# A change to a kernel

A Trainium2 kernel in raw Bass. Each change is traced through the code before it is run; then its result is given, and at the end why.

## The inputs

From the reference program:

~~~python
kernel_name = 'mk_flamingo_gated_d2_seqx_r4_67c017'
~~~

The reference program's inputs, by name, type and shape:

~~~text
x: float32 [4, 512, 512]
ctx_512: float32 [4, 512, 128]
g_xattn: float32 [2]
g_ffn: float32 [2]
L0_xattn_Wq: float32 [2048, 512]
L0_xattn_w_kc_q: float32 [16, 128, 384]
L0_xattn_w_kc_kv: float32 [16, 128, 128]
L0_xattn_W_qr: float32 [16, 384, 64]
L0_xattn_W_kr: float32 [16, 128, 64]
L0_xattn_Wo: float32 [512, 2048]
L0_ffn_lut: float32 [16]
L0_ffn_gate_idx: int32 [1376, 512]
L0_ffn_up_idx: int32 [1376, 512]
L0_ffn_down_idx: int32 [512, 1376]
L1_xattn_Wq: float32 [128, 128]
L1_xattn_Wk: float32 [128, 128]
L1_xattn_gamma_raw: float32 []
L1_ffn_gate_w: float32 [64, 512]
L1_ffn_w_gate: float32 [64, 512, 256]
L1_ffn_w_up: float32 [64, 512, 256]
L1_ffn_w_down: float32 [64, 256, 512]
~~~

## The kernel

This version passes the check below. Parts that the changes do not touch are left out, as marked.

~~~python
from contextlib import ExitStack
import numpy as np
import concourse.bass as bass
from concourse import mybir
ALU = mybir.AluOpType
ACT = mybir.ActivationFunctionType
F32 = mybir.dt.float32
F32R = mybir.dt.float32r
BF16 = mybir.dt.bfloat16
I32 = mybir.dt.int32
U32 = mybir.dt.uint32
AX = mybir.AxisListType.X
P = 128
BATCH, SEQ, DIM = 4, 512, 512
T = BATCH * SEQ
TILES = T // P
KT = DIM // P
SEQ_T = SEQ // P
HEADS, HK, D_C, D_CQ, ROT = 16, 128, 128, 384, 64
QT = D_CQ // P
UNITS = HEADS * BATCH
# ... lines 22 to 29 left out
TOP = int(SEQ * 0.3)
# ... lines 31 to 38 left out
def need(eng, sem, n):
    if isinstance(n, int) and n <= 0:
        return
    eng.wait_ge(sem, n)
# ... lines 43 to 57 left out
    def sb(name, shape, dt=F32):
        return stack.enter_context(nc.sbuf_tensor(name, shape, dt))
# ... lines 60 to 81 left out
def phase_prepare(nc, a, x_sb, xT, kvT, kv, ident, g):
    with ExitStack() as stack:
        sb, banks, sem = scoped(nc, stack)
# ... lines 85 to 95 left out
        affo = sb("affo", [P, 2, SEQ])
# ... lines 97 to 108 left out
        ktab = flat[:, 3 * T:3 * T + 2 * SEQ].rearrange("p (c t) -> p c t", c=2)
        ttab = flat[:, 3 * T + 2 * SEQ:3 * T + 3 * SEQ].rearrange("p (i d) -> p i d", d=D_C)
        stab = flat[:, 3 * T + 3 * SEQ:4 * T].rearrange("p (i d) -> p i d", d=D_C)
# ... lines 112 to 137 left out
        def _(sp):
# ... lines 139 to 143 left out
            for dst, src in ((ttab, a["ttab"]), (stab, a["stab"]),
                             (tok, a["ctx"].rearrange("(i p) d -> p i d", p=P))):
# ... lines 146 to 150 left out
            for b in range(BATCH):
                sp.dma_start(x_sb[:, b * SEQ_T:(b + 1) * SEQ_T, :],
                             a["x"][b * SEQ:(b + 1) * SEQ, :].rearrange("(i p) d -> p i d", p=P))\
# ... lines 154 to 175 left out
        def _(pe):
            pe.wait_ge(s_ctx, 48)
            for n in range(BATCH):
                for m, w in enumerate((wqa, wka)):
# ... lines 180 to 182 left out
                    pe.matmul(ps[4 + k % 4][:, :], w[:, :], ctxT[:, n * SEQ:(n + 1) * SEQ], start=True, stop=True)\
                        .then_inc(s_qk, 1)
            pe.wait_ge(s_qkc, 2 * BATCH)
            for n in range(BATCH):
                pe.wait_ge(s_win[n], 64)
                for h in range(n * GROUP, (n + 1) * GROUP):
# ... lines 189 to 199 left out
                    pe.matmul(ps[4 + j][:, :], qaT[:, h * P:(h + 1) * P], kaT[:, n * SEQ:(n + 1) * SEQ],
# ... lines 201 to 210 left out
        def _(act):
# ... lines 212 to 216 left out
            for k in range(2 * BATCH):
                act.wait_ge(s_qk, k + 1)
                n, dst = k // 2, (qaT, kaT)[k % 2]
                act.activation(dst[:, n * SEQ:(n + 1) * SEQ], ps[4 + k % 4][:, :], ACT.Copy).then_inc(s_qkc, 1)
            act.wait_ge(s_gate, 64)
            act.activation(g["th"][:, 0:4], g["raw"][:, 0:4], ACT.Tanh).then_inc(s_tanh, 1)
            act.activation(g["th"][:, 4:5], g["raw"][:, 4:5], ACT.Tanh, scale=0.5).then_inc(s_tanh, 1)
            act.wait_ge(s_tanh, 2)
            for n in range(BATCH):
                for h in range(n * GROUP, (n + 1) * GROUP):
                    act.wait_ge(s_fold, 2 * h + 1)
                    act.activation(w1[:, h, :], ps[2 * (h % 2)][:, 0:D_CQ], ACT.Copy).then_inc(s_foldc, 1)
                    act.wait_ge(s_fold, 2 * h + 2)
                    act.activation(w2[:, h, :], ps[2 * (h % 2) + 1][:, :], ACT.Copy, scale=g["th"][:, 0:1])\
                        .then_inc(s_foldc, 1)
                    act.wait_ge(s_aff, h + 1)
                    if h >= 2:
                        act.wait_ge(s_affo[h % 2], 16 * (h // 2))
                    act.activation(affo[:, h % 2, :], ps[4 + h % 2][:, :], ACT.Copy).then_inc(s_affc, 1)
                for t in range(n * SEQ_T, (n + 1) * SEQ_T):
                    act.wait_ge(s_tr, t + 1)
                    act.activation(xT[:, :, t * P:(t + 1) * P],
                                   ps[6 + t % 2][:, :].rearrange("p (k c) -> p k c", k=KT), ACT.Copy)\
                        .then_inc(s_out, 1)
        @block.vector
        def _(dve):
            dve.wait_ge(s_ctx, 48)
            dve.wait_ge(s_kvT, 48)
            for b in range(BATCH):
                c = slice(b * SEQ, (b + 1) * SEQ)
                dve.tensor_tensor(straight[:, c], ctxT[:, c], ktab[:, 0, :], ALU.mult)
                ins = dve.tensor_tensor(swapped[:, c], swapped[:, c], ktab[:, 1, :], ALU.mult)
            ins.then_inc(s_rope, 1)
            dve.wait_ge(s_rope, 1)
            dve.tensor_tensor(swapped[:, :], straight[:, :], swapped[:, :], ALU.add).then_inc(s_rope, 1)
            dve.wait_ge(s_rope, 2)
            dve.tensor_copy(kvT[:, 0, :], swapped[:, :]).then_inc(s_rope, 1)
            dve.wait_ge(s_rope, 3)
            dve.tensor_tensor(kvT[:, 1, :], swapped[:, :], kvT[:, 0, :], ALU.subtract).then_inc(s_rope, 1)
            H = D_C // 2
            dve.wait_ge(s_kv, 48)
            for b in range(BATCH):
                r = slice(b * SEQ_T, (b + 1) * SEQ_T)
                dve.tensor_tensor(kv[:, r, :], tok[:, r, :], ttab, ALU.mult)
                dve.tensor_tensor(tmp[:, r, 0:H], tok[:, r, H:], stab[:, :, 0:H], ALU.mult)
                ins = dve.tensor_tensor(tmp[:, r, H:], tok[:, r, 0:H], stab[:, :, H:], ALU.mult)
            ins.then_inc(s_rope, 1)
            dve.wait_ge(s_rope, 5)
            dve.tensor_tensor(kv[:, :, :], kv[:, :, :], tmp, ALU.add).then_inc(s_rope, 1)
            ch = Chain(dve, s_ch)
            for b in range(BATCH):
                dve.wait_ge(s_x[b], 16)
                lo = b * SEQ_T
                norm_stats(dve, ch, [x_sb[:, lo + j, :] for j in range(SEQ_T)], stats[:, lo:lo + SEQ_T, :],
                           mv[:, lo:lo + SEQ_T, :], ve[:, lo:lo + SEQ_T]).then_inc(s_var, 1)
                dve.wait_ge(s_rstd, b + 1)
                if b == 0:
                    dve.wait_ge(s_rope, 6)
                for t in range(lo, lo + SEQ_T):
                    if t >= 4:
                        dve.wait_ge(s_tr, t - 3)
                    dve.tensor_scalar(xn[:, t % 4, :], x_sb[:, t, :], mv[:, t, 0:1], rstd[:, t:t + 1],
                                      ALU.subtract, ALU.mult).then_inc(s_xn, 1)
            ch = Chain(dve, s_gsm)
            dve.wait_ge(s_tanh, 2)
            ch.link(dve.tensor_scalar(g["tmp"][:, 0:1], g["th"][:, 4:5], 0.5, 0.5, ALU.mult, ALU.add))
            ch.link(dve.tensor_scalar(g["tmp"][:, 1:2], g["tmp"][:, 0:1], -1.0, 1.0, ALU.mult, ALU.add))
            ch.add(dve.tensor_tensor(g["mix"][:, 0:1], g["tmp"][:, 1:2], g["th"][:, 1:2], ALU.mult))
            ch.link(dve.tensor_tensor(g["tmp"][:, 2:3], g["tmp"][:, 0:1], g["th"][:, 1:2], ALU.mult))
            ch.add(dve.tensor_scalar(g["mix"][:, 1:2], g["tmp"][:, 2:3], 0.25, None, ALU.mult))
def phase_attention(nc, a, x_sb, xT, kvT, kv, ident, g):
    with ExitStack() as stack:
        sb, banks, sem = scoped(nc, stack)
        rot = sb("rot", [P, 2 * QT, SEQ])
        wq = sb("wq", [P, KT, HK])
        wc_raw = sb("wc_raw", [P, 4 * P])
        w2_raw = sb("w2_raw", [P, DIM])
        wc = sb("wc", [P, 2, 4 * P], F32R)
        w1 = sb("w1", [P, D_CQ])
        w2 = sb("w2", [P, 2, DIM], F32R)
        qT = sb("qT", [P, 2, SEQ], F32R)
        prod = sb("prod", [P, 6, SEQ])
        qrot = sb("qrot", [P, QT, SEQ])
# ... lines 300 to 305 stand in the diff
        rsum = sb("rsum", [P, 2, SEQ_T])
        aff = sb("affin", [P, SEQ])
        left = sb("left", [P, SEQ])
        tanh = sb("tanh", [P, SEQ])
        kept = sb("kept", [P, SEQ])
        top8 = sb("top8", [P, 8])
        idx = sb("idx", [P, LUT_CHUNK], I32)
        pick = sb("pick", [P, PICKS, LUT_CHUNK])
        wsum = sb("wsum", [P, LUT_CHUNK])
        ps_q, = banks("ps_q", 1)
        ps_r = banks("ps_r", 2)
        ps_s = banks("ps_s", 2)
        ps_t = banks("ps_t", 3)
        out_bank = (ps_t[2], ps_t[0], ps_t[1], ps_q)
        names = """rot_in
            wq_in wc_in w1_in w2_in aff_in idx_in
            q_full ab_full cc_full qp_full s_full t_full ctx_full o_full
# ... lines 323 to 329 stand in the diff
        SHARES = (((0, 0), (0, 6)), ((0, 1), (6, 10)), ((1, 2), (10, 11))), \
                 (((2, 4), (11, 15)), ((4, 7), (15, 19)), ((7, 7), (19, 21))), \
                 (((7, 9), (21, 25)), ((9, 12), (25, 29)), ((12, 12), (29, 31))), \
                 (((12, 14), (31, 35)), ((14, 16), (35, 39)), ((16, 16), (39, 2 * ROUNDS + 3)))
        def loop(eng, body):
            body(0)
            with eng.Fori(1, HEADS - 1) as i:
                body(i)
            body(HEADS - 1)
        @block.sync
        def _(sp):
            def load(dst, src, h, what):
                sp.dma_start(dst, src[bass.ds(h, 1), :, :].rearrange("o p n -> p (o n)"))\
                    .then_inc(s[what], 16)
            wq_f = wq[:, :, :].rearrange("p k n -> p (k n)")
            def weights(h):
                need(sp, s["q_full"], h * 4)
                load(wq_f, a["wq"], h, "wq_in")
                need(sp, s["wc_hi"], h)
                need(sp, s["wc_lo"], h)
                load(wc_raw[:, :], a["wc"], h, "wc_in")
                if isinstance(h, int) and h == 0:
                    sp.dma_start(rot[:, :, :], a["rot"]).then_inc(s["rot_in"], 16)
                need(sp, s["w2_hi"], h)
                need(sp, s["w2_lo"], h)
                load(w2_raw[:, :], a["w2"], h, "w2_in")
                need(sp, s["qp_full"], h * 4)
                load(w1[:, :], a["w1"], h, "w1_in")
                need(sp, s["picked"], h * LUT)
                load(idx[:, :], a["idx"], h, "idx_in")
                need(sp, s["kept_made"], h)
                need(sp, s["tanh_done"], h)
                load(aff[:, :], a["aff"], h, "aff_in")
            def body(h):
                weights(h)
            loop(sp, body)
        @block.gpsimd
        def _(pool):
            def ab_add(u):
                pool.wait_ge(s["b_mul"], u + 1)
                need(pool, s["qp_full"], u)
                for t in range(2):
                    pool.tensor_tensor(qrot[:, t, :], prod[:, 2 * t, :], prod[:, 2 * t + 1, :], ALU.add)\
                        .then_inc(s["ab_add"], 1)
            def c_add(u):
                pool.wait_ge(s["cc_mul"], u + 1)
                pool.tensor_tensor(qrot[:, 2, :], prod[:, 4, :], prod[:, 5, :], ALU.add).then_inc(s["c_add"], 1)
            def pick_add(h, k):
                pool.wait_ge(s["picked"], h * LUT + k + 1)
                if k == 0:
                    need(pool, s["w_out"], h * 16)
                    stand(pool)
                    pool.tensor_copy(wsum[:, :], pick[:, 0, :]).then_inc(s["pick_added"], 1)
                else:
                    pool.wait_ge(s["pick_added"], h * LUT + k)
                    pool.tensor_tensor(wsum[:, :], wsum[:, :], pick[:, k % PICKS, :], ALU.add)\
                        .then_inc(s["pick_added"], 1)
            def low_part(w, raw, name, h):
# ... lines 388 to 393 stand in the diff
            def body(h):
                for b in range(BATCH):
                    u = h * 4 + b
                    if b == 1:
                        low_part(w2, w2_raw, "w2", h)
# ... lines 399 to 405 stand in the diff
                        c_add(u + 1)
# ... lines 407 to 412 stand in the diff
                act.wait_ge(s["q_full"], u + 1)
                need(act, s["cc_full"], u * 2)
                act.activation(qT[:, 0, :], ps_q[:, :], ACT.Copy).then_inc(s["q_evac"], 1)
            def evac_qp(u):
                act.wait_ge(s["qp_full"], u + 1)
                act.activation(qp[:, 0, :], ps_q[:, :], ACT.Copy).then_inc(s["qp_evac"], 1)
            def exps(u, b, js):
                for j in js:
                    act.wait_ge(s["max_done"], u * 4 + j + 1)
                    if j == 0:
                        need(act, s["t_full"], u * 4 - 4)
                    act.activation(attn[:, b % 2, j, :], ps_s[j % 2][:, :], ACT.Exp, bias=nmax[:, b % 2, j:j + 1],
                                   accum_out=esum[:, b % 2, j:j + 1]).then_inc(s["exp_done"], 1)
            def evac_back(u):
                for j in range(SEQ_T):
                    act.wait_ge(s["t_full"], u * 4 + j + 1)
                    if j == 0:
                        need(act, s["ctx_full"], u)
                    act.activation(attnT[:, :, j * P:(j + 1) * P],
                                   ps_t[j % 3][:, :].rearrange("p (l c) -> p l c", l=SEQ_T), ACT.Copy)\
                        .then_inc(s["t_evac"], 1)
# ... lines 434 to 439 stand in the diff
                act.dma_start(a["kept"][bass.ds(h, 1), :, :].rearrange("o p n -> p (o n)"), kept[:, :])\
                    .then_inc(s["aff_out"], 16)
                act.wait_ge(s["pick_added"], h * LUT + LUT)
                act.dma_start(a["lutw"][:, bass.ds(h * LUT_CHUNK, LUT_CHUNK)], wsum[:, :])\
                    .then_inc(s["w_out"], 16)
            def high_part(w, raw, name, h, last_read, n):
                act.wait_ge(s[name + "_in"], h * 16 + 16)
                need(act, s[last_read], n)
                act.activation(w[:, 0, :], raw[:, :], ACT.Copy).then_inc(s[name + "_hi"], 1)
            high_part(wc, wc_raw, "wc", 0, "cc_full", 0)
            evac_q(0)
            def body(h):
                for b in range(BATCH):
                    u = h * 4 + b
                    first = isinstance(h, int) and u == 0
                    last = isinstance(h, int) and u == UNITS - 1
                    if b == 1:
                        high_part(w2, w2_raw, "w2", h, "o_full", h * 16)
                    if b == 3 and not last:
                        high_part(wc, wc_raw, "wc", h + 1, "cc_full", h * 8 + 8)
                    if not first:
                        evac_back(u - 1)
                    evac_qp(u)
                    if not first:
                        evac_ctx(u - 1)
                    exps(u, b, (0, 1))
                    if not last:
                        evac_q(u + 1)
                    exps(u, b, (2, 3))
                    if b == 1:
                        act.wait_ge(s["aff_in"], h * 16 + 16)
                        need(act, s["kept_made"], h)
                        act.activation(tanh[:, :], aff[:, :], ACT.Tanh, scale=0.5 * AFF_SCALE)\
                            .then_inc(s["tanh_done"], 1)
                    if b == 3:
                        store(h)
            loop(act, body)
            evac_back(UNITS - 1)
            evac_ctx(UNITS - 1)
            act.wait_ge(s["aff_out"], 16 * HEADS)
            act.wait_ge(s["w_out"], 16 * HEADS)
        @block.tensor
        def _(pe):
            def q_heads(u, b, h):
                if b == 0:
                    pe.wait_ge(s["wq_in"], h * 16 + 16)
                need(pe, s["qp_evac"], u)
                for k in range(KT):
                    mm = pe.matmul(ps_q[:, :], wq[:, k, :], xT[:, k, b * SEQ:(b + 1) * SEQ],
                                   start=(k == 0), stop=(k == KT - 1))
                mm.then_inc(s["q_full"], 1)
            def latent(u, b, h, which, rs=(0, 1)):
                if which == 0 and 0 in rs:
                    if b == 0:
                        pe.wait_ge(s["wc_hi"], h + 1)
                        pe.wait_ge(s["wc_lo"], h + 1)
                    pe.wait_ge(s["q_evac"], u + 1)
                    need(pe, s["cc_mul"], u)
                for r in rs:
                    if which == 1:
                        pe.wait_ge(s["a_mul" if r == 0 else "b_mul"], u + 1)
                    c = (2 * which + r) * P
                    low = (lambda: pe.wait_ge(s["q_lo"], u + 1)) if which == 0 and r == 0 else None
                    mm = split_product(pe, ps_r[r][:, :], (wc[:, 0, c:c + P], wc[:, 1, c:c + P]),
                                       (qT[:, 0, :], qT[:, 1, :]), True, True, low)
                    mm.then_inc(s["ab_full" if which == 0 else "cc_full"], 1)
            def query(u, b, h):
                if b == 0:
                    pe.wait_ge(s["w1_in"], h * 16 + 16)
                need(pe, s["o_add"], u * 4 - 4)
                for t in range(QT):
                    if t < 2:
                        pe.wait_ge(s["ab_add"], u * 2 + t + 1)
                    else:
                        pe.wait_ge(s["c_add"], u + 1)
                    mm = pe.matmul(ps_q[:, :], w1[:, t * P:(t + 1) * P], qrot[:, t, :],
                                   start=(t == 0), stop=(t == QT - 1))
                mm.then_inc(s["qp_full"], 1)
            def scores(u, b, j):
                if j == 0:
                    pe.wait_ge(s["qp_lo"], u + 1)
                need(pe, s["exp_done"], u * 4 + j - 1)
                q, k = slice(j * P, (j + 1) * P), slice(b * SEQ, (b + 1) * SEQ)
                split_product(pe, ps_s[j % 2][:, :], (qp[:, 0, q], qp[:, 1, q]), (kvT[:, 0, k], kvT[:, 1, k]),
                              True, True).then_inc(s["s_full"], 1)
            def turn(u, b, j):
                pe.wait_ge(s["exp_done"], u * 4 + j + 1)
                if j < 3:
                    need(pe, s["o_add"], u * 4 - 4 + (2, 3, 1)[j])
                else:
                    pe.wait_ge(s["t_evac"], u * 4 + 1)
                for l in range(SEQ_T):
                    tr = pe.transpose(ps_t[j % 3][:, l * P:(l + 1) * P], attn[:, b % 2, j, l * P:(l + 1) * P],
                                      ident[:, :])
                tr.then_inc(s["t_full"], 1)
            def context(u, b):
                pe.wait_ge(s["t_evac"], u * 4 + 4)
                for l in range(SEQ_T):
                    mm = pe.matmul(ps_t[1][:, :], kv[:, b * SEQ_T + l, :], attnT[:, l, :],
                                   start=(l == 0), stop=(l == SEQ_T - 1))
                mm.then_inc(s["ctx_full"], 1)
            def output(u, b, h, j):
                if j == 0:
                    if b == 0:
                        pe.wait_ge(s["w2_hi"], h + 1)
                        pe.wait_ge(s["w2_lo"], h + 1)
                    pe.wait_ge(s["ctx_lo"], u + 1)
                q = slice(j * P, (j + 1) * P)
                split_product(pe, out_bank[j][:, :], (ctx[:, 0, q], ctx[:, 1, q]), (w2[:, 0, :], w2[:, 1, :]),
                              True, True)\
                    .then_inc(s["o_full"], 1)
            q_heads(0, 0, 0)
            latent(0, 0, 0, 0)
            latent(0, 0, 0, 1)
            def body(h):
                for b in range(BATCH):
                    u = h * 4 + b
                    first = isinstance(h, int) and u == 0
                    last = isinstance(h, int) and u == UNITS - 1
                    pb, ph = (b - 1) % 4, h if b else h - 1
                    nb, nh = (b + 1) % 4, h if b < 3 else h + 1
                    if not first:
                        for j in range(SEQ_T):
                            turn(u - 1, pb, j)
                    query(u, b, h)
                    if not first:
                        context(u - 1, pb)
                    scores(u, b, 0)
                    scores(u, b, 1)
                    if not last:
                        q_heads(u + 1, nb, nh)
                    scores(u, b, 2)
                    if not first:
                        output(u - 1, pb, ph, 0)
                    if not last:
                        latent(u + 1, nb, nh, 0)
                    scores(u, b, 3)
                    if not first:
                        output(u - 1, pb, ph, 1)
                        output(u - 1, pb, ph, 2)
                    if not last:
                        latent(u + 1, nb, nh, 1, (0,))
                    if not first:
                        output(u - 1, pb, ph, 3)
                    if not last:
                        latent(u + 1, nb, nh, 1, (1,))
            loop(pe, body)
            for j in range(SEQ_T):
                turn(UNITS - 1, 3, j)
            context(UNITS - 1, 3)
            for j in range(SEQ_T):
                output(UNITS - 1, 3, HEADS - 1, j)
        @block.vector
        def _(dve):
            def rope_ab(u, r):
                dve.wait_ge(s["ab_full"], u * 2 + r + 1)
                need(dve, s["ab_add"], u * 2)
                for t, tab in (((0, 0), (3, QT + 1)), ((1, QT), (2, 1)))[r]:
                    ins = dve.tensor_tensor(prod[:, t, :], ps_r[r][:, :], rot[:, tab, :], ALU.mult)
                ins.then_inc(s["a_mul" if r == 0 else "b_mul"], 1)
            def rope_c(u, ts):
                need(dve, s["c_add"], u)
                for t in ts:
                    dve.wait_ge(s["cc_full"], u * 2 + t + 1)
                    ins = dve.tensor_tensor(prod[:, 4 + t, :], ps_r[t][:, :], rot[:, 2 + QT * t, :], ALU.mult)
                if t == 1:
                    ins.then_inc(s["cc_mul"], 1)
            def maxes(u, b, js):
                for j in js:
                    dve.wait_ge(s["s_full"], u * 4 + j + 1)
                    dve.tensor_reduce(nmax[:, b % 2, j:j + 1], ps_s[j % 2][:, :], AX, ALU.max, negate=True)\
                        .then_inc(s["max_done"], 1)
            def add_out(u, b, js):
                dve.wait_ge(s["recip"], u + 1)
                for j in js:
                    dve.wait_ge(s["o_full"], u * 4 + j + 1)
                    need(dve, s["o_add"], u * 4 - 12 + j)
                    xt = x_sb[:, b * SEQ_T + j, :]
                    dve.scalar_tensor_tensor(xt, out_bank[j][:, :], rsum[:, b % 2, j:j + 1], xt, ALU.mult, ALU.add)\
                        .then_inc(s["o_add"], 1)
            def sums(u, b):
                dve.wait_ge(s["exp_done"], u * 4 + 4)
                dve.reciprocal(rsum[:, b % 2, :], esum[:, b % 2, :]).then_inc(s["recip"], 1)
            def topk(h, n):
                base = h * TOPK_OPS
                src = aff if n < 2 else left
                if n == 0:
                    dve.wait_ge(s["aff_in"], h * 16 + 16)
                    need(dve, s["kept_made"], h)
                if n < 2 * ROUNDS + 2:
                    need(dve, s["topk"], base + n)
                if n <= 2 * ROUNDS:
                    stand(dve)
                if n <= 2 * ROUNDS and n % 2 == 0:
                    dve.max(top8[:, :], src[:, :]).then_inc(s["topk"], 1)
                elif n < 2 * ROUNDS:
                    dve.match_replace(left[:, :], top8[:, :], src[:, :], LOWEST).then_inc(s["topk"], 1)
                elif n == 2 * ROUNDS + 1:
                    k = TOP - 8 * ROUNDS - 1
                    dve.tensor_scalar(left[:, :], aff[:, :], top8[:, k:k + 1], None, ALU.is_ge)\
                        .then_inc(s["topk"], 1)
                else:
                    dve.wait_ge(s["topk"], base + TOPK_OPS)
                    dve.wait_ge(s["tanh_done"], h + 1)
                    need(dve, s["aff_out"], h * 16)
                    dve.scalar_tensor_tensor(kept[:, :], tanh[:, :], 1.0, left[:, :], ALU.add, ALU.mult)\
                        .then_inc(s["kept_made"], 1)
            def pick_entry(h, k):
                if k == 0:
                    dve.wait_ge(s["idx_in"], h * 16 + 16)
                need(dve, s["pick_added"], h * LUT + k + 1 - PICKS)
                dve.tensor_scalar(pick[:, k % PICKS, :], idx[:, :], float(k), g["lut"][:, k:k + 1], ALU.is_equal,
                                  ALU.mult).then_inc(s["picked"], 1)
            def background(h, share):
                (k, k_end), (n, n_end) = share
                while k < k_end or n < n_end:
                    if n < n_end:
                        topk(h, n)
                        n += 1
                    if k < k_end:
                        pick_entry(h, k)
                        k += 1
            def low_part(pair, ps, name, u):
                dve.wait_ge(s[name + "_evac"], u + 1)
                dve.tensor_tensor(pair[:, 1, :], ps[:, :], pair[:, 0, :], ALU.subtract).then_inc(s[name + "_lo"], 1)
            low_part(qT, ps_q, "q", 0)
            dve.wait_ge(s["rot_in"], 16)
            rope_ab(0, 0)
            rope_ab(0, 1)
            rope_c(0, (0, 1))
            def body(h):
                for b in range(BATCH):
                    u = h * 4 + b
                    first = isinstance(h, int) and u == 0
                    last = isinstance(h, int) and u == UNITS - 1
# ... lines 675 to 682 stand in the diff
                        low_part(qT, ps_q, "q", u + 1)
                    maxes(u, b, (2,))
                    if not last:
                        rope_ab(u + 1, 0)
                    maxes(u, b, (3,))
                    if not last:
                        rope_ab(u + 1, 1)
                    sums(u, b)
                    if not first:
                        add_out(u - 1, (b - 1) % 4, (0, 1, 2))
                    if not last:
                        rope_c(u + 1, (0,))
                    if not first:
                        add_out(u - 1, (b - 1) % 4, (3,))
# ... lines 697 to 703 stand in the diff
        sb, banks, sem = scoped(nc, stack)
        lw = sb("lw", [P, FT, F_W])
        xT = sb("xT2", [P, 2, KT, SEQ], F32R)
        gu = sb("gu", [P, 2, 2, GU_W], F32R)
        dn = sb("dn", [P, 2, 2, DIM], F32R)
        hcut = sb("hcut2", [P, 2, 2, SEQ], F32R)
        th = sb("th2", [P, SEQ])
        u = sb("u2", [P, SEQ])
        h = sb("h2", [P, SEQ])
        xn = sb("xn2", [P, SEQ_T, DIM])
        stats = sb("stats2", [P, SEQ_T, 6])
        mv = sb("mv2", [P, SEQ_T, 2])
        ve = sb("ve2", [P, SEQ_T])
        half = sb("half2", [P, SEQ_T])
        rstd = sb("rstd2", [P, SEQ_T])
        kept = sb("kept_m", [P, SEQ_T, SEQ])
        stats3 = sb("stats3", [P, SEQ_T, 6])
        mv3 = sb("mv3", [P, SEQ_T, 2])
        ve3 = sb("ve3", [P, SEQ_T])
        rstd3 = sb("rstd3", [P, SEQ_T])
        scl = sb("scl", [P, SEQ_T])
        shift = sb("shift", [P, SEQ_T])
        xnT = sb("xnT", [P, SEQ_T, DIM])
        gw = sb("gw", [P, KT, EXPERTS])
        logit = sb("logit", [P, SEQ_T, EXPERTS])
        rest = sb("rest", [P, SEQ_T, EXPERTS])
        top8 = sb("rtop8", [P, SEQ_T, 8])
        nmax = sb("rnmax", [P, SEQ_T])
        prob = sb("prob", [P, SEQ_T, EXPERTS])
        psum_e = sb("psum_e", [P, SEQ_T])
        rden = sb("rden", [P, SEQ_T])
        sel = sb("sel", [P, SEQ_T, EXPERTS])
        selb = sb("selb", [P, SEQ_T, EXPERTS], BF16)
        valid = sb("valid", [P, SEQ_T, EXPERTS])
        taken = sb("taken", [P, EXPERTS])
        takenb = sb("takenb", [P, EXPERTS], BF16)
        count = sb("count", [P, EXPERTS])
        posp = sb("posp", [P, SEQ_T, EXPERTS])
        w = sb("rw", [P, SEQ_T, EXPERTS])
        before = sb("before", [P, P], BF16)
        ones = sb("ones", [P, P], BF16)
        zeros = sb("zeros", [P, DIM])
        ps_g, ps_u = banks("ps_gu", 2)
        ps_o = banks("ps_o", SEQ_T)
        ps_m = banks("ps_m", 2)
        ps_x = (ps_m[0], ps_m[1], ps_g, ps_u)
        w_group = (range(0, 1), range(1, 2), range(2, 5), range(5, FT))
        s_w = [sem(f"f_w{i}") for i in range(len(w_group))]
        s = {n: sem("f_" + n) for n in """half ch var rstd xn_made xt_full xt_evac x_lo gu_hi gu_lo d_hi d_lo
            g_full u_full tanh_done u_made h_made h_hi h_lo down o_add
            kept_in gw_in const a_full a_used m_var m_rstd m_ch x_new m_xn xn_out acc_out m_xt_full m_xt_evac
            l_full nmax prob_done selb_made p_full routed""".split()}
        block = stack.enter_context(nc.Block())
        STATS = 2 * SEQ_T
        def loop(eng, body):
            body(0)
            with eng.Fori(1, BATCH - 1) as b:
                body(b)
            body(BATCH - 1)
        def last(b):
            return isinstance(b, int) and b == BATCH - 1
        @block.sync
        def _(sp):
            for i, tiles in enumerate(w_group):
                for f in tiles:
                    sp.dma_start(lw[:, f, :], a["lutw"][:, f * F_W:(f + 1) * F_W]).then_inc(s_w[i], 16)
            sp.dma_start(gw[:, :, :], a["gw"]).then_inc(s["gw_in"], 16)
            sp.wait_ge(s["const"], 4)
            for k in range(HALVES):
                sp.dma_start(a["acc"][T + k * P:T + (k + 1) * P, :], zeros[:, :]).then_inc(s["acc_out"], 16)
            for m in range(BATCH):
                need(sp, s["x_new"], m * SEQ_T)
                sp.dma_start(kept[:, :, :], a["kept"][m * SEQ_T:(m + 1) * SEQ_T].rearrange("i p n -> p i n"))\
                    .then_inc(s["kept_in"], 16)
                rows = slice(m * SEQ, (m + 1) * SEQ)
                sp.wait_ge(s["x_new"], (m + 1) * SEQ_T)
                sp.dma_start(a["acc"][rows].rearrange("(i p) d -> p i d", p=P), x_sb[:, m * SEQ_T:(m + 1) * SEQ_T, :])\
                    .then_inc(s["acc_out"], 16)
                sp.wait_ge(s["m_xn"], (m + 1) * SEQ_T)
                sp.dma_start(a["xn"][rows].rearrange("(i p) d -> p i d", p=P), xn[:, :, :]).then_inc(s["xn_out"], 16)
# ... lines 784 to 786 left out
        def _(pe):
# ... lines 788 to 806 left out
            def down(b, f):
# ... lines 808 to 810 left out
                if f == 0:
                    need(pe, s["o_add"], b * SEQ_T)
# ... lines 813 to 854 left out
            def body(b):
                mix = not (isinstance(b, int) and b == 0)
# ... lines 857 to 884 left out
        def _(act):
            def high_gu(b, f):
# ... lines 887 to 890 left out
                act.activation(gu[:, f % 2, 0, :], lw[:, f, 0:GU_W], ACT.Copy).then_inc(s["gu_hi"], 1)
            def high_d(b, f):
                n = b * FT + f
                need(act, s["down"], n if f == 0 else n - 1)
                act.activation(dn[:, f % 2, 0, :], lw[:, f, GU_W:], ACT.Copy).then_inc(s["d_hi"], 1)
            def evac_x(b):
                for j in range(SEQ_T):
                    act.wait_ge(s["xt_full"], b * SEQ_T + j + 1)
                    act.activation(xT[:, 0, :, j * P:(j + 1) * P],
                                   ps_x[j][:, :].rearrange("p (k c) -> p k c", k=KT), ACT.Copy)\
# ... lines 901 to 904 left out
            def evac_mixed(m, js):
                for j in js:
                    act.wait_ge(s["m_xt_full"], m * SEQ_T + j + 1)
                    act.activation(xnT[:, j, :], ps_m[j % 2][:, :], ACT.Copy).then_inc(s["m_xt_evac"], 1)
# ... lines 909 to 913 left out
            def body(b):
                mix = not (isinstance(b, int) and b == 0)
                for f in range(FT):
# ... lines 917 to 929 left out
                    act.activation(hcut[:, f % 2, 0, :], h[:, :], ACT.Copy).then_inc(s["h_hi"], 1)
# ... lines 931 to 943 left out
        def _(pool):
# ... lines 945 to 947 left out
            def low_parts(b, f):
                n = b * FT + f
                pool.wait_ge(s["gu_hi"], n + 1)
                pool.tensor_tensor(gu[:, f % 2, 1, :], lw[:, f, 0:GU_W], gu[:, f % 2, 0, :], ALU.subtract)\
                    .then_inc(s["gu_lo"], 1)
                pool.wait_ge(s["d_hi"], n + 1)
                pool.tensor_tensor(dn[:, f % 2, 1, :], lw[:, f, GU_W:], dn[:, f % 2, 0, :], ALU.subtract)\
# ... lines 955 to 969 left out
            def body(b):
                mix = not (isinstance(b, int) and b == 0)
# ... lines 972 to 986 left out
        def _(dve):
# ... lines 988 to 993 left out
            def normed(b):
# ... lines 995 to 997 left out
                for j in range(SEQ_T):
                    dve.tensor_scalar(xn[:, j, :], x_tile(b, j), mv[:, j, 0:1], rstd[:, j:j + 1],
                                      ALU.subtract, ALU.mult).then_inc(s["xn_made"], 1)
            def low_x(b):
                for j in range(SEQ_T):
                    dve.wait_ge(s["xt_evac"], b * SEQ_T + j + 1)
                    part = slice(j * P, (j + 1) * P)
                    dve.tensor_tensor(xT[:, 1, :, part], ps_x[j][:, :].rearrange("p (k c) -> p k c", k=KT),
                                      xT[:, 0, :, part], ALU.subtract).then_inc(s["x_lo"], 1)
# ... lines 1007 to 1022 left out
            def mixing(m, step):
                tiles = [x_tile(m, j) for j in range(SEQ_T)]
                if step == 0:
                    dve.wait_ge(s["o_add"], m * SEQ_T + SEQ_T)
# ... lines 1027 to 1054 left out
                if step == 6:
                    dve.wait_ge(s["m_rstd"], m * 2 + 2)
                    if isinstance(m, int):
                        need(dve, s["xn_out"], m * 16)
                    for j in range(SEQ_T):
                        dve.tensor_scalar(xn[:, j, :], tiles[j], mv3[:, j, 0:1], rstd3[:, j:j + 1],
                                          ALU.subtract, ALU.mult).then_inc(s["m_xn"], 1)
            def routing(m, step):
# ... lines 1063 to 1079 left out
                if step == 9:
# ... lines 1081 to 1100 left out
                    for part in range(3):
                        dst = r["parts"][:, bass.ds(m * SEQ_T, SEQ_T), part, :]
                        ch.link(dve.tensor_copy(dst, w[:, :, :]))
                        if part < 2:
                            ch.link(dve.tensor_tensor(w[:, :, :], w[:, :, :], dst, ALU.subtract))
                    assert ch.n == ROUTE_OPS - PLACE
            def body(b):
                mix = not (isinstance(b, int) and b == 0)
                for f in range(FT):
# ... lines 1110 to 1118 left out
                    dve.tensor_tensor(hcut[:, f % 2, 1, :], h[:, :], hcut[:, f % 2, 0, :], ALU.subtract)\
# ... lines 1120 to 1131 left out
                for j in range(SEQ_T):
                    dve.scalar_tensor_tensor(x_tile(b, j), ps_o[j][:, :], g["th"][:, 2:3], x_tile(b, j),
                                             ALU.mult, ALU.add).then_inc(s["o_add"], 1)
# ... lines 1135 to 1138 left out
def phase_experts(nc, a, ident, g, r):
    with ExitStack() as stack:
        sb, banks, sem = scoped(nc, stack)
# ... lines 1142 to 1169 left out
        s = {n: sem("e_" + n) for n in """const slots cur_made pick_made tab_full tab_read ch tabled xt_full xt_evac
            gu_full tanh_done u_made h_made y_full y_evac scat g_hi g_lo u_hi u_lo d_hi d_lo h_hi h_lo x_lo""".split()}
# ... lines 1172 to 1177 left out
        def last_group(i):
            return isinstance(i, int) and i > 0
# ... lines 1180 to 1195 left out
        def _(pool):
# ... lines 1197 to 1226 left out
            def low_part(w, i, q, ahead):
                e, k = i * GROUP + q + ahead, (q + ahead) % 2
                pool.wait_ge(s[w + "_hi"], e + 1)
                pool.tensor_tensor(cut[w][:, k, 1, :], raw[w][:, k, :], cut[w][:, k, 0, :], ALU.subtract)\
                    .then_inc(s[w + "_lo"], 1)
            gather(0, 0, 0)
            low_part("g", 0, 0, 0)
            low_part("u", 0, 0, 0)
            gather(0, 1, 0)
            def body(i):
                for q in range(GROUP):
                    if not (isinstance(i, int) and i == 0 and q == 0):
                        scatter(i, q, 1)
                    if not (last_group(i) and q == GROUP - 1):
                        low_part("g", i, q, 1)
                        low_part("u", i, q, 1)
# ... lines 1243 to 1310 left out
        def _(act):
            def evac_x(i, q, ahead):
                e = i * GROUP + q + ahead
                for n in range(HALVES):
                    act.wait_ge(s["xt_full"], e * 2 + n + 1)
                    act.activation(xgT[:, 0, :, n * P:(n + 1) * P], ps_x[n][:, :].rearrange("p (k c) -> p k c", k=KT),
                                   ACT.Copy).then_inc(s["xt_evac"], 1)
            def high_part(w, i, q, ahead):
# ... lines 1319 to 1321 left out
                act.activation(cut[w][:, k, 0, :], raw[w][:, k, :], ACT.Copy).then_inc(s[w + "_hi"], 1)
# ... lines 1323 to 1325 left out
            def body(i):
                for q in range(GROUP):
# ... lines 1328 to 1339 left out
                    act.activation(hcut[:, 0, :], hT[:, :], ACT.Copy).then_inc(s["h_hi"], 1)
# ... lines 1341 to 1343 left out
                    for n in range(HALVES):
                        act.wait_ge(s["y_full"], e * 2 + n + 1)
                        act.activation(y[:, q % 2, n, :], ps_y[n][:, :], ACT.Copy, scale=weight[:, q, n:n + 1])\
# ... lines 1347 to 1349 left out
        def _(dve):
# ... lines 1351 to 1363 left out
            def make_table(i, q, ahead):
# ... lines 1365 to 1377 left out
                ch.link(dve.tensor_tensor(empty[:, :], spare[:, :], empty[:, :], ALU.subtract))
# ... lines 1379 to 1381 left out
            def low_part_d(i, q, ahead):
                e, k = i * GROUP + q + ahead, (q + ahead) % 2
                dve.wait_ge(s["d_hi"], e + 1)
                dve.tensor_tensor(cut["d"][:, k, 1, :], raw["d"][:, k, :], cut["d"][:, k, 0, :], ALU.subtract)\
                    .then_inc(s["d_lo"], 1)
            def low_part_x(i, q, ahead):
                e = i * GROUP + q + ahead
                dve.wait_ge(s["xt_evac"], e * 2 + 2)
                for n in range(HALVES):
                    half = slice(n * P, (n + 1) * P)
                    ins = dve.tensor_tensor(xgT[:, 1, :, half], ps_x[n][:, :].rearrange("p (k c) -> p k c", k=KT),
                                            xgT[:, 0, :, half], ALU.subtract)
# ... lines 1394 to 1404 left out
            def body(i):
                for q in range(GROUP):
# ... lines 1407 to 1417 left out
                    dve.tensor_tensor(hcut[:, 1, :], hT[:, :], hcut[:, 0, :], ALU.subtract).then_inc(s["h_lo"], 1)
# ... lines 1419 to 1426 left out
        def sb(name, shape, dt=F32):
            return stack.enter_context(nc.sbuf_tensor(name, shape, dt))
# ... lines 1429 to 1452 left out
def tables():
    half = D_CQ // 2
    sin, cos = rope(SEQ, D_CQ)
# ... lines 1456 to 1458 left out
    sin, cos = rope(SEQ, D_C)
# ... lines 1460 to 1466 left out
def kernel(**inputs):
# ... lines 1468 to 1475 left out
    ctx = v["ctx_512"].reshape(T, D_C)
    arrays = {
        "x": v["x"].reshape(T, DIM), "ctx": ctx, "ctxT": ctx.T,
# ... lines 1479 to 1496 left out
    for name, shape in (("w1", (HEADS, P, D_CQ)), ("w2", (HEADS, P, DIM)), ("aff", (TILES, P, SEQ)),
                        ("kept", (TILES, P, SEQ)), ("lutw", (P, LUT_W)), ("xn", (T, DIM))):
# ... lines 1499 to 1502 left out
    return result.results[0]["out"][:T].reshape(BATCH, SEQ, DIM)
~~~

## The check

Each version is built for the chip and then run in the instruction-level simulator with its race detector on. The run must end, and the outputs must be finite and agree with the reference within bounds. A version can fail by a data race, a semaphore race, a deadlock, NaN or inf, wrong values, a read of memory that it has not written, or a refusal by the build. The simulator fills memory that was never written with NaN and refuses most reads of bytes that still belong to an earlier tile.

## Change 1, to the kernel above

~~~diff
--- before.py
+++ after.py
@@ -300,6 +300,7 @@
         qp = sb("qp", [P, 2, SEQ], F32R)
         attn = sb("attn", [P, 2, SEQ_T, SEQ])
         attnT = sb("attnT", [P, SEQ_T, SEQ])
+        ctx_raw = sb("ctx_raw", [P, SEQ])
         ctx = sb("ctx", [P, 2, SEQ], F32R)
         nmax = sb("nmax", [P, 2, SEQ_T])
         esum = sb("esum", [P, 2, SEQ_T])
@@ -323,7 +324,7 @@
             q_evac qp_evac exp_done t_evac ctx_evac tanh_done
             max_done a_mul b_mul cc_mul c_add o_add recip topk kept_made picked
             ab_add pick_added aff_out w_out
-            wc_hi wc_lo w2_hi w2_lo q_lo qp_lo ctx_lo""".split()
+            wc_hi wc_lo w2_hi w2_lo q_lo qp_lo ctx_lo ctx_copied""".split()
         s = {n: sem("a_" + n) for n in names}
         block = stack.enter_context(nc.Block())
         TOPK_OPS = 2 * ROUNDS + 2
@@ -388,6 +389,10 @@
                 pool.wait_ge(s[name + "_in"], h * 16 + 16)
                 pool.wait_ge(s[name + "_hi"], h + 1)
                 pool.tensor_tensor(w[:, 1, :], raw[:, :], w[:, 0, :], ALU.subtract).then_inc(s[name + "_lo"], 1)
+            def ctx_low(u):
+                pool.wait_ge(s["ctx_evac"], u + 1)
+                pool.wait_ge(s["ctx_copied"], u + 1)
+                pool.tensor_tensor(ctx[:, 1, :], ctx_raw[:, :], ctx[:, 0, :], ALU.subtract).then_inc(s["ctx_lo"], 1)
             low_part(wc, wc_raw, "wc", 0)
             ab_add(0)
             c_add(0)
@@ -399,7 +404,12 @@
                     if b == 3 and not (isinstance(h, int) and h == HEADS - 1):
                         low_part(wc, wc_raw, "wc", h + 1)
                     (k0, _), (_, k1) = SHARES[b][0][0], SHARES[b][2][0]
-                    for k in range(k0, min(k1, k0 + 4)):
+                    between = k0 if b == 0 else k0 + 2
+                    for k in range(k0, between):
+                        pick_add(h, k)
+                    if not (isinstance(h, int) and u == 0):
+                        ctx_low(u - 1)
+                    for k in range(between, min(k1, k0 + 4)):
                         pick_add(h, k)
                     if not (isinstance(h, int) and u == UNITS - 1):
                         ab_add(u + 1)
@@ -407,6 +417,7 @@
                     for k in range(k0 + 4, k1):
                         pick_add(h, k)
             loop(pool, body)
+            ctx_low(UNITS - 1)
         @block.scalar
         def _(act):
             def evac_q(u):
@@ -434,6 +445,7 @@
             def evac_ctx(u):
                 act.wait_ge(s["ctx_full"], u + 1)
                 need(act, s["o_full"], u * 4)
+                act.activation(ctx_raw[:, :], ps_t[1][:, :], ACT.Copy).then_inc(s["ctx_copied"], 1)
                 act.activation(ctx[:, 0, :], ps_t[1][:, :], ACT.Copy).then_inc(s["ctx_evac"], 1)
             def store(h):
                 act.wait_ge(s["kept_made"], h + 1)
@@ -675,8 +687,6 @@
                     background(h, SHARES[b][0])
                     low_part(qp, ps_q, "qp", u)
                     background(h, SHARES[b][1])
-                    if not first:
-                        low_part(ctx, ps_t[1], "ctx", u - 1)
                     maxes(u, b, (0, 1))
                     background(h, SHARES[b][2])
                     if not last:
@@ -697,7 +707,6 @@
                     if not last:
                         rope_c(u + 1, (1,))
             loop(dve, body)
-            low_part(ctx, ps_t[1], "ctx", UNITS - 1)
             add_out(UNITS - 1, 3, range(4))
 def phase_swiglu_mix(nc, a, x_sb, ident, g, r):
     with ExitStack() as stack:
~~~

### Trace

1. The diff, hunk by hunk.
- Hunk 1: new SBUF tensor `ctx_raw`, `[P, SEQ]` fp32.
- Hunk 2: new semaphore `ctx_copied`.
- Hunk 3: new GpSimd helper `ctx_low(u)`: waits `ctx_evac`, `ctx_copied`; reads `ctx_raw`, `ctx[:, 0, :]`; writes `ctx[:, 1, :]`; increments `ctx_lo`.
- Hunk 4: the first `pick_add` loop splits at `between`, with `ctx_low(u - 1)` in the gap.
- Hunk 5: `ctx_low(63)` after the GpSimd loop.
- Hunk 6: `evac_ctx` gains a ScalarE copy `ps_t[1]` to `ctx_raw`, incrementing `ctx_copied`.
- Hunks 7 and 8: VectorE `low_part(ctx, ps_t[1], "ctx", ...)` is removed from the loop and the tail, with its wait on `ctx_evac`.

2. Legality and space. `ctx_low` has only SBUF operands. Its form, fp32 minus F32R into F32R, is that of GpSimd's `low_part` on `wc`, with all partitions read by the core that owns them. `ctx_raw` adds 512 × 4 = 2 KiB per partition. The printed tensors of this phase total about 80 KiB; the outer tensors (`x_sb`, `xT`, `kvT`, `kv`) are allocated in lines left out, so no total is formed. One semaphore is added to about 45.

3. Counts. `evac_ctx(u - 1)` runs for u = 1..63, then `evac_ctx(63)`: 64 increments each of `ctx_copied` and `ctx_evac`. `ctx_low` runs for 0..62 in the loop and 63 after it, so `ctx_lo` reaches 64, which `output(63, ..., 0)` needs. Each semaphore has one incrementing engine. The pick split: b=0 has k0=0, k1=2, between=0: picks 0,1 after `ctx_low`. b=1 has k0=2, k1=7: picks 2,3, `ctx_low`, 4,5, then 6. b=2: 7,8 | 9,10 | 11. b=3: 12,13 | 14,15. All 16 picks remain, in order.

4. First read of `ctx_raw`. `ctx_low(0)` waits `ctx_copied >= 1`, posted by the copy that fills all 512 columns, and `ctx_evac >= 1` for `ctx[:, 0, :]`. Both inputs are written before they are read. `ctx_raw` holds the fp32 bank value, so the difference equals the old `ps - pair[:, 0, :]`.

5. Can ScalarE overwrite `ctx_raw` or `ctx[:, 0, :]` while `ctx_low(u - 1)` reads them? `evac_ctx(u)` waits `o_full >= u * 4`; for u=1 that is 4, all of `output(0, ...)`, whose j=0 waited `ctx_lo >= 1`, the completion of `ctx_low(0)`. For u=63 it is 252, behind `ctx_lo >= 63`. The line `need(act, s["o_full"], u * 4)` closes it.

6. Can `ctx_low(u)` overwrite `ctx[:, 1, :]` while `output(u - 1)` reads it? It waits `ctx_evac >= u + 1`, from a copy issued after `o_full >= 4u`. Ordered through ScalarE.

7. Bank `ps_t[1]`, which is also `out_bank[2]`. Its readers after `context(u)` are now two ScalarE copies. The next write is `output(u, ..., 2)`, later in TensorE's stream than `pe.wait_ge(s["ctx_lo"], u + 1)` in j=0. `ctx_lo` follows both `ctx_copied` and `ctx_evac`, each attached to its copy. `out_bank[1]`, `ps_t[0]`, and `out_bank[0]`, `ps_t[2]`, were last read by `evac_back`, covered by `t_evac >= u * 4 + 4` in `context`. Before the copies, VectorE's last read of the bank is `add_out(u - 1, ..., 2)`; `turn(u, b, 1)` waits `o_add >= 4u - 1`, and `ctx_full` comes later. The two copies are neighbours on one engine reading one bank into different tensors; the Trainium skill, PSUM — Partial Sum Buffer, describes collisions between two different engines. No conflict.

8. What did the removed VectorE wait also order? After `ctx_evac >= u`, VectorE ran `maxes`, `background(h, SHARES[b][2])`, `low_part(qT)`, `rope_*`, `sums`, `add_out`. `maxes(u, b, (0, 1))` writes `nmax[:, b % 2]`, last read by `exps(u - 2)`; `sums(u - 2)` earlier in VectorE's stream waited `exp_done >= 4(u - 2) + 4`. `add_out(u - 1)` waits `o_full`, which lies behind `ctx_lo`. In the tail, `add_out(63)` waits `recip` and `o_full` up to 256. For TensorE, `ctx_lo` formerly implied VectorE had finished `low_part(qp, u)`, a reader of `ps_q`; `scores(u, b, 0)` waits `qp_lo >= u + 1` before `q_heads(u + 1)` and `output(..., 3)`. The later read of `ps_q`, `low_part(qT, u + 1)`, is covered by the `q_lo` callback passed in `latent(u + 1, ..., 0)` and by `a_mul >= u + 2` in `latent(..., 1, (0,))`, posted after it on VectorE. Nothing loses its order.

9. Deadlock: what does `ctx_low(u - 1)` need? `evac_ctx(u - 1)` follows `evac_qp(u)` and needs `context(u - 1)`, after `turn(u - 1)` and `query(u)`. `query(u)` needs `ab_add(u)`, `c_add(u)`, issued in GpSimd's trip u − 1, and `o_add >= 4u - 4`, from `output(u - 2)`, behind `ctx_low(u - 2)`. At b=2 ScalarE's trip u − 1 ran `high_part(w2)` needing `o_full >= 16h`, from `ctx_low(4h - 1)`, earlier. At b=0 `store(h - 1)` needs `pick_added >= 16h`; picks 14,15 sit in trip 4h − 1. All come earlier in GpSimd's stream.

10. What stands before `ctx_low(u - 1)` on GpSimd? At b=1, `low_part(w2, h)` needs `w2_hi >= h + 1`, first in ScalarE's trip. Picks 2,3 come from `SHARES[1][0]`, VectorE's first block; likewise 7,8 and 12,13. At b=3, `low_part(wc, h + 1)` needs `high_part(wc, h + 1)`, waiting `cc_full >= 8h + 8`, reached in TensorE's trip 4h + 2, and the `wc` load. That load follows `wq(h + 1)`, which waits `q_full >= 4h + 4`, from `q_heads(4h + 3)` in the same trip, and the `aff(h)` and `idx(h)` loads. None needs `output(4h + 2)`.

11. Does VectorE stall on `pick_added` behind `ctx_low`? `pick_entry` needs `pick_added >= 16h + k + 1 - PICKS`; `PICKS` is defined in lines left out. `qp_lo(u)` comes after block 0 only; its picks need adds issued before `ctx_low`: pick 3 needs at most pick 2, pick 8 at most pick 7. Blocks 1 and 2 may stall until `ctx_low(u - 1)` ends, but step 9 shows the waits of `ctx_low(u - 1)` need only VectorE work of trip u − 1, and by step 10 the picks ahead of it come from VectorE's first block. At b=0, pick 0 needs adds of the previous head, and `pick_add(h, 0)` follows `ctx_low(4h - 1)`, with `w_out >= 16h` from `store(h - 1)`, earlier on ScalarE. `ab_add(u + 1)` still follows, after `b_mul`, and `output(u - 1, 0)` needs only `ctx_lo`. No cycle.

12. Weighing. Counts match, every new read has a writer and a wait, and no cycle appears. The SBUF total and `PICKS` are unseen; the growth is 2 KiB. The riskiest new access is the overwrite of the single `ctx_raw` buffer while GpSimd may still read it, closed by `need(act, s["o_full"], u * 4)` through the `ctx_lo` wait in `output`. The forecast is a pass.

Verdict before the run: it passes the check (chance of passing: 85 in 100).

### Result

The version failed with a data race.

~~~text
PsumBankConflict: PSUM bank conflict (core 0): PE WRITE(ps_q0) and the earlier DVE READ(ps_q0) both use PSUM bank 0, partitions 0-31, and nothing orders them: the earlier instruction is DVE instruction #2077 and engine PE is only synchronized with DVE instructions through #2076.
Prior Instruction I-3950 : DVE TensorScalarPtr wait:S[a_o_add]>=239 out=[dt.float32@x_sb_set+5632:[[8192, 128], [1, 512]]] in=[dt.float32@ps_q0_set:[[512, 128], [1, 512]], dt.float32@rsum_set+3:[[8, 128], [1, 1]], dt.float32@x_sb_set+5632:[[8192, 128], [1, 512]]] op0=AluOpType.mult reverse0=False op1=AluOpType.add reverse1=False apply_transpose=False is_tensor_scalar_addr=False is_scalar_tensor_tensor=True is_tensor_tensor_scan=False negate_second_output=False  update:S[a_o_add]++1
Current Instruction I-2759 :  PE Matmult out=[dt.float32@ps_q0_set:[[512, 128], [1, 512]]] in=[dt.float32r@w2_set:[[1024, 128], [1, 512]], dt.float32r@ctx_set+384:[[1024, 128], [1, 128]]] start_tensor_calc=True stop_tensor_calc=False tile_size=(128, 128) tile_position=(0, 0) 
~~~

## Trying a fix

The message sets a TensorE write of `ps_q` against an earlier VectorE read. The VectorE wait `a_o_add >= 239` is `u * 4 - 12 + j` with u=62, j=3: `add_out(62, 2, (3,))`, which posts count 252. The TensorE operand `ctx_set+384` is `q` for j=3, in the tail's `output(63, 3, 15, 3)`. Inside the loop, `query(u)` waits `o_add >= u * 4 - 4` before `output(u - 1, ..., 3)`; the tail has no `query`, and its `turn` calls reach only 251. Previously `ctx_lo >= 64` came from VectorE after all of trip 63. Moving that increment to `ctx_low(63)` on GpSimd dropped the order. TensorE needs count 252 before the tail outputs. The other three banks keep their waits in `turn`, so one tail wait suffices.

~~~diff
--- before.py
+++ after.py
@@ -600,4 +600,5 @@
                 turn(UNITS - 1, 3, j)
             context(UNITS - 1, 3)
+            pe.wait_ge(s["o_add"], UNITS * 4 - 4)
             for j in range(SEQ_T):
                 output(UNITS - 1, 3, HEADS - 1, j)
~~~

The wait for 252 covers `add_out(62, 2, (3,))` before any tail output. It cannot deadlock: that addition needs `o_full >= 252`, posted by `output(62, ..., 3)` earlier on TensorE. The next `o_add` increment needs `o_full >= 253`, so it follows the wait and brings no semaphore race. Inside the loop, `qp_lo >= u + 1` already orders trip u - 1 of VectorE before the outputs. A second fault hidden behind this one is the remaining risk, and it looks small. Chance of passing: 92 in 100.

The patched version passed the check.

The pass confirms that the wait for 252 orders the reported pair, and the check finds no second fault behind it; the patched version was not run on a chip. It cures the fault and keeps the change whole. The tail outputs j=0 to 2 now wait for `add_out(62, 2, (3,))` too, though only j=3 writes `ps_q`. A wait inside `output` at j=3 would be narrower.

## Why change 1 failed

The Trainium skill, PSUM — Partial Sum Buffer, states the rule: two engines on one bank and quadrant need a semaphore between them, and an overlap raises a collision error and mostly gives the reader wrong data. Before the change, VectorE's tail `low_part(ctx, ps_t[1], "ctx", UNITS - 1)` stood behind the read on its in-order queue. A chip has the same unordered pair; harm needs VectorE's read to be unfinished when TensorE reaches the write, and no run on a chip is shown.

The trace in hindsight. Step 8 went wrong at "Nothing loses its order". Its sentence "In the tail, `add_out(63)` waits `recip` and `o_full` up to 256" is true but not enough. The step checked VectorE's own waits in the tail, but not what `ctx_lo >= 64` had told TensorE about VectorE's progress. It listed two readers of `ps_q`, both `low_part`, and missed `add_out(..., (3,))`. Step 7 visited `out_bank[0]`, `[1]` and `[2]` and skipped `out_bank[3]`. Step 12 inherited the miss: it named the `ctx_raw` overwrite as the riskiest access and forecast a pass.

The printed code showed the gap: `out_bank` ends in `ps_q`, and the lines after `loop(pe, body)` never call `query`, which carries the covering wait. The patched version puts that wait into those lines.

Step 2's "about 80 KiB" was low: the larger printed tensors, `ctx_raw` included, total 91.5 KiB without `idx`, `pick` and `wsum`. Its "about 45" semaphores were 42 before the change. Neither count affected the verdict. Step 11's "`output(u - 1, 0)` needs only `ctx_lo`" leaves out the waits on `w2_hi` and `w2_lo` for the first batch of a head; `w2_hi` is posted ahead of `evac_ctx(u - 1)` in ScalarE's stream and `w2_lo` ahead of `ctx_low(u - 1)` in GpSimd's, so no cycle follows.

To carry over. When a semaphore's increment moves to another engine, list every earlier access of the old engine that its waiters were thereby ordered behind, in SBUF and in each PSUM bank under all its names. Each one that conflicts with a later access of a waiter needs another wait, an explicit drain or a draining barrier that orders the two. Redo that check for the code after the loop, where calls that carry a covering wait may be absent.
